# A change to a kernel

A Trainium2 kernel in raw Bass. Each change is traced through the code before it is run; then its result is given, and at the end why.

## The inputs

From the reference program:

~~~python
kernel_name = 'mk_sandwich_d2_jaxref_r8_56bda2'
~~~

The reference program's inputs, by name, type and shape:

~~~text
L0_attn_x: float32 [16, 256, 128]
L0_attn_w_qkv: float32 [128, 3072]
L0_attn_w_out: float32 [1024, 128]
L0_attn_b_out: float32 [128]
L0_ffn_sw1: float32 [128, 256]
L0_ffn_sw2: float32 [128, 256]
L0_ffn_sw3: float32 [256, 128]
L0_ffn_ew1: float32 [8, 128, 256]
L0_ffn_ew2: float32 [8, 128, 256]
L0_ffn_ew3: float32 [8, 256, 128]
L0_ffn_rw: float32 [128, 8]
L0_ffn_rb: float32 [8]
L1_attn_Wq: float32 [128, 128]
L1_attn_Wk: float32 [128, 128]
L1_attn_Wv: float32 [128, 128]
L1_attn_Wo: float32 [128, 128]
L1_attn_gw: float32 [1, 8]
L1_attn_sw: float32 [1, 8]
L1_ffn_gate_w: float32 [16, 128]
L1_ffn_gate_b: float32 [16]
L1_ffn_We1: float32 [16, 128, 64]
L1_ffn_be1: float32 [16, 64]
L1_ffn_We2: float32 [16, 64, 128]
L1_ffn_be2: float32 [16, 128]
L1_ffn_We3: float32 [16, 128, 64]
L1_ffn_be3: float32 [16, 64]
L1_ffn_ws1: float32 [128, 128]
L1_ffn_bs1: float32 [128]
L1_ffn_ws2: float32 [128, 128]
L1_ffn_bs2: float32 [128]
L1_ffn_ws3: float32 [128, 128]
L1_ffn_bs3: float32 [128]
~~~

## The kernel

This version passes the check below. Parts that the changes do not touch are left out, as marked.

~~~python
import numpy as np
import concourse.bass as bass
from concourse import mybir
from contextlib import ExitStack
F32 = mybir.dt.float32
F32R = mybir.dt.float32r
I32 = mybir.dt.int32
U32 = mybir.dt.uint32
ALU = mybir.AluOpType
ACT = mybir.ActivationFunctionType
AX = mybir.AxisListType.X
P = 128
TILES = 4
W = TILES * P
EPS = 1e-5
def at(it, per, n):
    return it * per + n
def as32(ap):
    return ap.bitcast(F32)
# ... lines 20 to 26 left out
class Chain:
    def __init__(self, eng, sem, passed, per):
        self.passed = passed
        self.eng, self.sem, self.per, self.it, self.n, self.base = eng, sem, per, 0, 0, 0
    def begin(self, it):
        self.base, self.it, self.n = self.n, it, 0
    def link(self, ins, apart=False):
        ins.then_inc(self.sem, 1)
        self.n += 1
        n = at(self.it, self.per, self.base + self.n)
        if apart:
            wait_apart(self.eng, self.sem, n, self.passed)
        else:
            self.eng.wait_ge(self.sem, n)
    def step(self, ins):
        ins.then_inc(self.sem, 1)
        self.n += 1
    def end(self):
        assert self.n == self.per, (self.n, self.per)
def row_stats(ch, tiles, stats, mean_var, var_eps, ready):
    dve = ch.eng
    for t in range(TILES):
        ins = dve.bn_stats(stats[:, t, :], tiles(t))
        if t < TILES - 1:
            ch.step(ins)
    ch.link(ins, apart=True)
    for t in range(TILES):
        ins = dve.bn_aggr(mean_var[:, t, :], stats[:, t, :])
        if t < TILES - 1:
            ch.step(ins)
    ch.link(ins)
    dve.tensor_scalar(var_eps[:, :], mean_var[:, :, 1], EPS, None, ALU.add).then_inc(ready, 1)
def inverse_std(pool, var_eps, minus_half, rstd, ready, n_ready, done):
    pool.wait_ge(ready, n_ready)
    pool.tensor_tensor(rstd[:, :], var_eps[:, :], minus_half[:, 0:TILES], ALU.pow).then_inc(done, 1)
def normalised(dve, tiles_out, tiles_in, mean_var, rstd):
    for t in range(TILES):
        ins = dve.tensor_scalar(tiles_out(t), tiles_in(t), mean_var[:, t, 0:1], rstd[:, t:t + 1],
                                ALU.subtract, ALU.mult)
    return ins
class Norms:
    def __init__(self, sb, sem, tag):
        self.stats = sb(f"{tag}_stats", [P, TILES, 6], F32)
        self.mean_var = sb(f"{tag}_mean_var", [P, TILES, 2], F32)
        self.var_eps = sb(f"{tag}_var_eps", [P, TILES], F32)
        self.rstd = sb(f"{tag}_rstd", [P, TILES], F32)
        self.branch = sb(f"{tag}_branch", [P, W], F32)
        self.y = sb(f"{tag}_y", [P, W], F32)
        self.var_ready = sem(f"{tag}_var_ready")
        self.rstd_ready = sem(f"{tag}_rstd_ready")
        self.y_ready = sem(f"{tag}_y_ready")
        self.y_transposed = sem(f"{tag}_y_transposed")
        self.yT_hi_ready = sem(f"{tag}_yT_hi_ready")
        self.yT_lo_ready = sem(f"{tag}_yT_lo_ready")
    def y_tile(self, t):
        return self.y[:, t * P:(t + 1) * P]
# ... lines 83 to 91 left out
def build(nc, a, out):
    x_in, w_qkv, w_out = a["L0_attn_x"], a["L0_attn_w_qkv"], a["L0_attn_w_out"]
    B, N, D = x_in.shape
    NT = B * N // P
    NBLK = NT // TILES
    INNER = w_out.shape[0]
    HEADS = 16
    DH = INNER // HEADS
    assert D == P and N == 2 * P and NBLK % 2 == 0
    E0, HID = a["L0_ffn_rw"].shape[1], a["L0_ffn_sw1"].shape[1]
    E1, INTER = a["L1_ffn_We1"].shape[0], a["L1_ffn_We1"].shape[2]
    ITS = NBLK // 2
    with ExitStack() as ctx:
        def sb(name, shape, dt):
            return ctx.enter_context(nc.sbuf_tensor(name, shape, dt))
        def sem(name):
            return ctx.enter_context(nc.semaphore(name))
        x = sb("x", [P, NBLK + 2, W], F32)
        delta = sb("delta", [P, NBLK + 3, W], F32)
        outT = sb("outT", [P, W], F32)
        ident = sb("ident", [P, P], F32)
        minus_half = sb("minus_half", [P, TILES], F32)
        bank = [ctx.enter_context(nc.psum_tensor(f"bank{i}", [P, W], F32)) for i in range(8)]
        b_out = sb("b_out", [P, 1], F32)
        raw0 = [sb(f"raw0_{i}", [P, (E0 + 1) * HID], F32) for i in range(2)]
        raw0_down = sb("raw0_down", [P, (E0 + 1) * HID], F32)
        raw0_router = sb("raw0_router", [P, E0], F32)
        rb = sb("rb", [P, TILES * E0], F32)
        raw1 = [sb(f"raw1_{i}", [P, (E1 + 2) * INTER], F32) for i in range(2)]
        raw1_down = sb("raw1_down", [P, (E1 + 2) * INTER], F32)
        raw1_gate = sb("raw1_gate", [E1, P], F32)
        be1 = sb("be1", [P, E1 // 2 + 1], F32)
        be3 = sb("be3", [P, E1 // 2 + 1], F32)
        be2 = sb("be2", [P, P], F32)
        bs2 = sb("bs2", [P, 1], F32)
        gate_b = sb("gate_b", [P, TILES, E1], F32)
        raw_lin = sb("raw_lin", [P, 4, P], F32)
        gw = sb("gw", [P, 1], F32)
        sw = sb("sw", [P, 1], F32)
        x_loaded = sem("x_loaded")
        attn_w_loaded = sem("attn_w_loaded")
        later_w_loaded = sem("later_w_loaded")
# ... lines 134 to 139 left out
def attention(nc, a, g):
    x, delta, ident, bank = g["x"], g["delta"], g["ident"], g["bank"]
    minus_half, b_out = g["minus_half"], g["b_out"]
    B, N, NBLK, INNER, HEADS, DH, ITS = (g[k] for k in ("B", "N", "NBLK", "INNER", "HEADS", "DH", "ITS"))
    x_loaded, attn_w_loaded, later_w_loaded = g["x_loaded"], g["attn_w_loaded"], g["later_w_loaded"]
    E0, HID, E1, INTER = g["E0"], g["HID"], g["E1"], g["INTER"]
    PAIRS = HEADS // 2
    SCALE = float(DH) ** -0.5
    ctx = ExitStack()
    with ctx:
        def sb(name, shape, dt):
            return ctx.enter_context(nc.sbuf_tensor(name, shape, dt))
        def sem(name):
# ... lines 153 to 158 stand in the diff
            def psem(name):
                return pctx.enter_context(nc.semaphore(name))
            wqkv_sb = psb("wqkv_sb", [P, 3 * INNER], F32)
            wout_sb = psb("wout_sb", [P, PAIRS, P], F32)
            wT = psb("wT", [P, 3, PAIRS, P], F32)
            ident_ready = psem("ident_ready")
            w_transposed = psem("w_transposed")
            w_copied = psem("w_copied")
# ... lines 167 to 173 stand in the diff
                h = head_of(4 * j % HEADS)
                return (A_w if j < HEADS // 4 else U_w)[k][:, h:h + 7:2, :]
# ... lines 176 to 231 stand in the diff
                    pool.wait_ge(ident_ready, 1)
                    pool.affine_select(out=ident[:, :], in_=ident[:, :], compare_op=ALU.not_equal, fill=1.0,
                                       base=0, pattern=[[-1, P]], channel_multiplier=1).then_inc(ident_ready, 1)
                    pool.memset(g["be2"][:, :], 0.0).then_inc(ident_ready, 1)
                    pool.memset(minus_half[:, :], -0.5)
# ... lines 237 to 242 stand in the diff
                    pe.wait_ge(attn_w_loaded, 48)
                    for j in range(3 * PAIRS):
                        ins = pe.transpose(bank[j // 4][:, j % 4 * P:(j % 4 + 1) * P], wqkv_sb[:, j * P:(j + 1) * P],
                                           ident[:, :])
                        if j % 4 == 3:
                            ins.then_inc(w_transposed, 1)
                    pe.wait_ge(w_copied, 3 * PAIRS // 4)
                    for j in range(2 * HEADS):
                        h = head_of(j % HEADS)
                        r = slice(DH * (h % 2), DH * (h % 2) + DH)
                        lhs, rhs = (wT[r, 0, h // 2, :], wT[r, 1, h // 2, :]) if j < HEADS else \
                            (wT[r, 2, h // 2, :], wout_sb[r, h // 2, :])
                        ins = pe.matmul(bank[j // 4][:, j % 4 * P:(j % 4 + 1) * P], lhs, rhs, start=True, stop=True)
                        if j % 4 == 3:
                            ins.then_inc(folded, 1)
                @block.scalar
                def _(act):
                    for j in range(3 * PAIRS // 4):
                        act.wait_ge(w_transposed, j + 1)
                        act.activation(wT[:, :, :, :].rearrange("p a c d -> p (a c d)")[:, j * W:(j + 1) * W],
                                       bank[j][:, :], ACT.Copy).then_inc(w_copied, 1)
                    for j in range(HEADS // 2):
                        act.wait_ge(folded, j + 1)
                        act.activation(bank_of(j, 0), bank[j][:, :].rearrange("p (h d) -> p h d", d=P), ACT.Copy,
# ... lines 267 to 303 stand in the diff
                pe.wait_ge(nb.y_ready, at(it, 2, n + 1))
                if n:
                    pe.wait_ge(delta_done, at(it, 2, n))
                for t in range(TILES):
                    ins = pe.transpose(m_bank[:, t * P:(t + 1) * P], nb.y_tile(t), ident[:, :])
                ins.then_inc(nb.y_transposed, 1)
            def project(it, h):
                if h % HEADS == 0:
                    pe.wait_ge(nb.yT_hi_ready, at(it, 2, h // HEADS + 1))
                    pe.wait_ge(nb.yT_lo_ready, at(it, 2, h // HEADS + 1))
                if h:
                    pe.wait_ge(z_hi_done, at(it, H2, h))
                    pe.wait_ge(z_lo_done, at(it, H2, h))
                y = [k[:, :] for k in yT[h // HEADS % 2]]
                product(pe, z_bank[:, :], [k[:, h % HEADS, :] for k in A_w], y).then_inc(z_done, 1)
            def scores(it, u):
                h, b = u // 2, u % 2
                if b == 0:
                    pe.wait_ge(z_hi_done, at(it, H2, h + 1))
                    pe.wait_ge(z_lo_done, at(it, H2, h + 1))
                if u >= 2:
                    pe.wait_ge(exp_done, at(it, U2, u - 1))
                keys = [k[:, b * N:(b + 1) * N] for k in yT[h // HEADS % 2]]
                for q in range(2):
                    ins = product(pe, s_bank[u % 2][:, q * N:(q + 1) * N],
                                  [k[:, b * N + q * P:b * N + (q + 1) * P] for k in z[h % 2]], keys)
                ins.then_inc(s_done, 1)
            def transpose_probs(it, u):
                pe.wait_ge(probs_ready, at(it, U2, u + 1))
                pe.wait_ge(t_hi_done, at(it, U2, u + 1))
                pe.wait_ge(t_lo_done, at(it, U2, u + 1))
# ... lines 335 to 338 left out
                ins.then_inc(t_done, 1)
            def mix(it, u):
                h, b = u // 2, u % 2
                pe.wait_ge(t_hi_done, at(it, U2, u + 3))
                pe.wait_ge(t_lo_done, at(it, U2, u + 3))
                if b == 0:
                    pe.wait_ge(c_hi_done, at(it, H2, h + 1))
                    pe.wait_ge(c_lo_done, at(it, H2, h + 1))
# ... lines 347 to 350 left out
                ins.then_inc(c_done, 1)
# ... lines 352 to 391 left out
        def _(act):
# ... lines 393 to 397 left out
            def z_hi(it, h):
# ... lines 399 to 401 left out
                act.activation(z[h % 2][0][:, :], z_bank[:, :], ACT.Copy).then_inc(z_hi_done, 1)
            def exps(it, u):
                act.wait_ge(max_done, at(it, U2, u + 1))
                if u >= 2:
                    act.wait_ge(t_done, at(it, U2, u - 1))
# ... lines 407 to 410 left out
                ins.then_inc(exp_done, 1)
            def pT_hi(it, u):
                act.wait_ge(t_done, at(it, U2, u + 1))
                act.wait_ge(c_done, at(it, U2, u + 1))
                act.activation(pT[u % 2][0][:, :], t_bank[u % 2][:, :], ACT.Copy).then_inc(t_hi_done, 1)
            def c_hi(it, h):
                act.wait_ge(c_done, at(it, U2, 2 * h + 4))
                act.wait_ge(o_done, at(it, H2, h + 1))
                act.activation(c[h % 2][0][:, :], c_bank[:, :], ACT.Copy).then_inc(c_hi_done, 1)
            act.sem_inc(t_hi_done, 2)
            act.sem_inc(c_hi_done, 1)
            act.sem_inc(outT_done, 1)
# ... lines 423 to 433 left out
            for h in range(-LEAD, 0):
                slot(0, h)
            with act.Fori(0, ITS) as it:
                for p in range(2):
                    for j in range(HEADS):
                        slot(it, HEADS * p + j)
                        if j == 8:
                            yT_hi(it, p + 1)
                    act.wait_ge(o_done, at(it, H2, HEADS * (p + 1) + 2))
                    act.wait_ge(back_done, at(it, 2, p + 1))
                    act.activation(outT[:, :], o_bank[:, :], ACT.Identity, bias=b_out[:, 0:1]).then_inc(outT_done, 1)
        @block.gpsimd
        def _(pool):
            def norm_probs(it, u):
                wait_apart(pool, inv_done, at(it, U2, u + 1), passed)
                for q in range(2):
# ... lines 450 to 463 stand in the diff
                for p in range(2):
                    for s in range(UN):
                        norm_probs(it, UN * p + s + 2 * LEAD - 1)
                        if s == 8:
                            inverse_std(pool, nb.var_eps, minus_half, nb.rstd, nb.var_ready, at(it, 2, p + 2),
                                        nb.rstd_ready)
                        if s == 13:
# ... lines 471 to 489 stand in the diff
                    .then_inc(nb.yT_lo_ready, 1)
            def z_lo(it, h):
                dve.wait_ge(z_hi_done, at(it, H2, h + 1))
                dve.tensor_tensor(z[h % 2][1][:, :], z_bank[:, :], as32(z[h % 2][0][:, :]), ALU.subtract)\
                    .then_inc(z_lo_done, 1)
            def maxima(it, u):
                dve.wait_ge(s_done, at(it, U2, u + 1))
                dve.tensor_reduce(neg_max[:, u % 2, :], s_bank[u % 2][:, :].rearrange("p (q k) -> p q k", q=2),
                                  AX, ALU.max, negate=True).then_inc(max_done, 1)
            def inverse_sums(it, u):
                dve.wait_ge(exp_done, at(it, U2, u + 1))
                dve.reciprocal(inv_sum[:, u % 2, :], row_sum[:, u % 2, :]).then_inc(inv_done, 1)
            def pT_lo(it, u):
                dve.wait_ge(t_hi_done, at(it, U2, u + 3))
                dve.tensor_tensor(pT[u % 2][1][:, :], t_bank[u % 2][:, :], as32(pT[u % 2][0][:, :]), ALU.subtract)\
                    .then_inc(t_lo_done, 1)
            def c_lo(it, h):
                dve.wait_ge(c_hi_done, at(it, H2, h + 2))
                dve.tensor_tensor(c[h % 2][1][:, :], c_bank[:, :], as32(c[h % 2][0][:, :]), ALU.subtract)\
# ... lines 509 to 517 stand in the diff
                if h >= -1:
                    pT_lo(it, 2 * h + 3)
                if h >= -2:
                    inverse_sums(it, 2 * h + 5)
                maxima(it, 2 * h + 6)
                if h >= -2:
                    pT_lo(it, 2 * h + 4)
# ... lines 525 to 528 left out
            def store(it, n):
                wait_apart(dve, back_done, at(it, 2, n + 1), passed)
                dve.tensor_copy(delta[:, it * 2 + n, :], m_bank[:, :]).then_inc(delta_done, 1)
            for h in range(-LEAD, 0):
                slot(0, h)
            with dve.Fori(0, ITS) as it:
                ch.begin(it)
                for p in range(2):
                    for j in range(HEADS):
                        slot(it, HEADS * p + j)
# ... lines 539 to 544 stand in the diff
                        if j == 8:
                            yT_lo(it, p + 1)
                ch.end()
            store(ITS, 0)
def split_weights(act, dve, pairs, hi_done, staged):
    for n, (raw, hi, lo) in enumerate(pairs):
        if act is not None:
            act.activation(hi, raw, ACT.Copy).then_inc(hi_done, 1)
        else:
            dve.wait_ge(hi_done, n + 1)
            dve.tensor_tensor(lo, raw, as32(hi), ALU.subtract).then_inc(staged, 1)
def experts(nc, a, g, layer):
    x, delta, ident, bank, minus_half = g["x"], g["delta"], g["ident"], g["bank"], g["minus_half"]
    NBLK, ITS = g["NBLK"], g["ITS"]
    E = g["E1"] if layer else g["E0"]
    LO = 32
    HALVES = 1 if layer else g["HID"] // P
    STEPS = E // 2 + 1 if layer else (E + 1) * HALVES
    SHARED = HALVES
    MAPS = (STEPS - SHARED) // HALVES
    raw = g["raw1"] if layer else g["raw0"]
    raw_down = g["raw1_down"] if layer else g["raw0_down"]
    be1, be3, be2, bs2, rb, gate_b = (g[k] for k in ("be1", "be3", "be2", "bs2", "rb", "gate_b"))
    tag = f"l{layer}e"
    NLATER = 16 * g["n_later"]
    ctx = ExitStack()
    with ctx:
        def sb(name, shape, dt):
            return ctx.enter_context(nc.sbuf_tensor(f"{tag}_{name}", shape, dt))
        def sem(name):
            return ctx.enter_context(nc.semaphore(f"{tag}_{name}"))
        up_w = [[sb(f"up{i}_{k}", [P, STEPS, P], F32R) for k in ("hi", "lo")] for i in range(2)]
        down_w = [sb(f"down_{k}", [P, STEPS, P], F32R) for k in ("hi", "lo")]
        router_w = [sb(f"router_{k}", [P, E], F32R) for k in ("hi", "lo")]
        be2_w = [sb(f"be2_{k}", [P, P], F32R) for k in ("hi", "lo")]
# ... lines 580 to 587 left out
            before = sb("before", [P, TILES, 16], F32)
            after = sb("after", [P, TILES, 16], F32)
        with ExitStack() as pctx:
            made = pctx.enter_context(nc.semaphore(f"{tag}_made"))
            hi_done = pctx.enter_context(nc.semaphore(f"{tag}_hi_done"))
# ... lines 593 to 605 left out
            with nc.Block() as block:
                @block.gpsimd
                def _(pool):
# ... lines 609 to 631 left out
                def _(pe):
                    pe.wait_ge(later_loaded(g), NLATER)
                    if layer:
                        pe.transpose(bank[0][:, 0:E], g["raw1_gate"][:, :], ident[0:E, 0:E]).then_inc(gate_transposed, 1)
                @block.scalar
                def _(act):
                    act.wait_ge(later_loaded(g), NLATER)
                    if layer:
                        act.wait_ge(gate_transposed, 1)
                        act.activation(gateT32[:, :], bank[0][:, 0:E], ACT.Copy).then_inc(gate_copied, 1)
                        act.wait_ge(gate_copied, 1)
                    split_weights(act, None, pairs, hi_done, lo_done)
                @block.vector
                def _(dve):
                    dve.wait_ge(later_loaded(g), NLATER)
                    dve.wait_ge(made, 4)
                    dve.tensor_copy(pick[:, :, :], pick32[:, :, :])
                    for t in range(TILES):
                        dve.tensor_copy(place[:, t, :], count[:, :])
                    split_weights(None, dve, pairs, hi_done, lo_done)
        nb = Norms(sb, sem, "n")
        yT = [[sb(f"yT_{k}{p}", [P, W], F32R) for k in ("hi", "lo")] for p in range(2)]
        silu = [sb(f"silu{p}", [P, W], F32) for p in range(2)]
        h = [sb(f"h{p}", [P, W], F32) for p in range(3)]
        h_w = [[sb(f"h_{k}{p}", [P, W], F32R) for k in ("hi", "lo")] for p in range(3)]
        outT = g["outT"]
        gT = [sb(f"gT{p}", [P, W], F32R) for p in range(2)]
        logit = sb("logit", [P, TILES, E], F32)
        probs = sb("probs", [P, TILES, E], F32)
# ... lines 661 to 668 left out
        a_bank, b_bank, o_bank, m_bank = bank[0:2], bank[2:4], bank[5], bank[6]
        gate_bank = (bank[4], bank[7])
        a_done, b_done, silu_done, prod_done = sem("a_done"), sem("b_done"), sem("silu_done"), sem("prod_done")
        map_done, h_done, h_hi_done, h_lo_done = sem("map_done"), sem("h_done"), sem("h_hi_done"), sem("h_lo_done")
        down_done, outT_done, back_done, delta_done = sem("down_done"), sem("outT_done"), sem("back_done"), sem("delta_done")
        logit_done = sem("logit_done")
        gate_ready, gT_done, gT_hi_ready, gT_lo_ready = sem("gate_ready"), sem("gT_done"), sem("gT_hi_ready"), sem("gT_lo_ready")
        branch_ready, x_added = sem("branch_ready"), sem("x_added")
        diff_ready, exp_ready = sem("diff_ready"), sem("exp_ready")
# ... lines 678 to 685 stand in the diff
            return k % STEPS >= SHARED
        def map_of(k):
            return k // STEPS * MAPS + (k % STEPS - SHARED) // HALVES
        def last_of(m):
            return m // MAPS * STEPS + SHARED + (m % MAPS + 1) * HALVES - 1
        logit_read = diff_ready
        @block.tensor
        def _(pe):
            def transpose_y(it, n):
                pe.wait_ge(nb.y_ready, at(it, 2, n + 1))
                if n and T_YT < T_OUT:
                    pe.wait_ge(gT_lo_ready, at(it, 2, n))
                elif n:
                    pe.wait_ge(delta_done, at(it, 2, n))
                for t in range(TILES):
                    ins = pe.transpose(m_bank[:, t * P:(t + 1) * P], nb.y_tile(t), ident[:, :])
                ins.then_inc(nb.y_transposed, 1)
            def route(it, n):
                pe.wait_ge(nb.yT_hi_ready, at(it, 2, n + 1))
                pe.wait_ge(nb.yT_lo_ready, at(it, 2, n + 1))
                for t in range(TILES):
                    ins = product(pe, m_bank[:, t * E:(t + 1) * E], [k[:, t * P:(t + 1) * P] for k in yT[n % 2]],
                                  [k[:, :] for k in router_w])
                ins.then_inc(logit_done, 1)
            def gates_across(it, n):
                pe.wait_ge(gate_ready, at(it, 2, n + 1))
                if T_YT < T_OUT and n:
                    pe.wait_ge(delta_done, at(it, 2, n))
                for t in range(TILES):
                    ins = pe.transpose(m_bank[:, t * P:(t + 1) * P], gate[:, t, :], ident[:, :])
# ... lines 716 to 782 left out
        def _(act):
# ... lines 784 to 844 left out
        def _(pool):
# ... lines 846 to 849 left out
            def rstd(it, n, second):
# ... lines 851 to 881 left out
        def _(dve):
# ... lines 883 to 893 left out
            def make_y(it, n):
                dve.wait_ge(nb.rstd_ready, at(it, 4, 2 * n + 2))
                if n:
                    dve.wait_ge(nb.y_transposed, at(it, 2, n))
                normalised(dve, nb.y_tile, lambda t: x[:, it * 2 + n, t * P:(t + 1) * P], nb.mean_var, nb.rstd)\
                    .then_inc(nb.y_ready, 1)
# ... lines 900 to 907 left out
            def gT_lo(it, n):
                dve.wait_ge(gT_hi_ready, at(it, 2, n + 1))
                lo = gT[n % 2][LO:LO + E, :]
# ... lines 911 to 1049 left out
def linear_attention(nc, a, g):
    x, delta, ident, bank, minus_half, raw = g["x"], g["delta"], g["ident"], g["bank"], g["minus_half"], g["raw_lin"]
    NBLK, ITS = g["NBLK"], g["ITS"]
# ... lines 1053 to 1057 left out
    ctx = ExitStack()
    with ctx:
        def sb(name, shape, dt):
            return ctx.enter_context(nc.sbuf_tensor(f"lin_{name}", shape, dt))
        def sem(name):
            return ctx.enter_context(nc.semaphore(f"lin_{name}"))
        proj32 = sb("proj32", [P, PROJ], F32)
        proj_w = [sb(f"proj_{k}", [P, PROJ], F32R) for k in ("hi", "lo")]
# ... lines 1066 to 1073 left out
        with nc.Block() as block:
            @block.gpsimd
            def _(pool):
                pool.memset(tri[:, :], 1.0).then_inc(made, 1)
                pool.memset(own[:, :], 1.0).then_inc(made, 1)
                pool.memset(ones[:, :], 1.0)
                pool.memset(o[1][:, :, :], 0.0)
                pool.wait_ge(made, 2)
                pool.affine_select(out=tri[:, :], in_=tri[:, :], compare_op=ALU.is_ge, fill=0.0, base=0,
                                   pattern=[[1, P]], channel_multiplier=-1)
                pool.affine_select(out=own[:, :], in_=own[:, :], compare_op=ALU.is_ge, fill=0.0, base=0,
                                   pattern=[[-d, H]], channel_multiplier=1).then_inc(made, 1)
                pool.wait_ge(made, 3)
                pool.affine_select(out=own[:, :], in_=own[:, :], compare_op=ALU.is_ge, fill=0.0, base=d - 1,
                                   pattern=[[d, H]], channel_multiplier=-1).then_inc(made, 1)
            @block.tensor
            def _(pe):
                for i in range(4):
                    ins = pe.transpose(bank[0][:, i * P:(i + 1) * P], raw[:, i, :], ident[:, :])
                ins.then_inc(folded, 1)
                pe.wait_ge(gated, 2)
                pe.matmul(bank[1][:, 0:H], raw[:, 1, :], sw_own[:, :], start=True, stop=True).then_inc(folded, 1)
            @block.vector
            def _(dve):
                dve.wait_ge(made, 4)
                dve.tensor_scalar(sw_own[:, :], own[:, :], g["sw"][:, 0:1], None, ALU.mult).then_inc(gated, 1)
                dve.tensor_scalar(proj32[:, QKV + H:], own[:, :], g["gw"][:, 0:1], None, ALU.mult).then_inc(gated, 1)
                dve.wait_ge(hi_done, 1)
                dve.tensor_tensor(proj_w[1][:, :], proj32[:, :], as32(proj_w[0][:, :]), ALU.subtract)
            @block.scalar
            def _(act):
                act.wait_ge(folded, 1)
                act.activation(proj32[:, 0:QKV], bank[0][:, 0:QKV], ACT.Copy).then_inc(copied, 1)
                act.activation(woT[:, :], bank[0][:, QKV:], ACT.Copy)
                act.wait_ge(folded, 2)
                act.activation(proj32[:, QKV:QKV + H], bank[1][:, 0:H], ACT.Copy).then_inc(copied, 1)
                act.wait_ge(copied, 2)
                act.wait_ge(gated, 2)
                act.activation(proj_w[0][:, :], proj32[:, :], ACT.Copy).then_inc(hi_done, 1)
        nb = Norms(sb, sem, "n")
        yT = [sb(f"yT_{k}", [P, W], F32R) for k in ("hi", "lo")]
# ... lines 1115 to 1127 left out
        p_bank, s_bank, m_bank, oT_bank, sum_bank = bank[0], [bank[1:3], bank[3:5]], bank[5], bank[6], bank[7]
        proj_done, proj_read, g1_ready, ln_done = sem("proj_done"), sem("proj_read"), sem("g1_ready"), sem("ln_done")
        sum_done, lc_ready, gexp_done, gc_ready = sem("sum_done"), sem("lc_ready"), sem("gexp_done"), sem("gc_ready")
        kw_ready, qg_ready, kv_ready, s_done = sem("kw_ready"), sem("qg_ready"), sem("kv_ready"), sem("s_done")
        qs_done, o_ready, oT_done, oT_ready = sem("qs_done"), sem("o_ready"), sem("oT_done"), sem("oT_ready")
        out_done, delta_done, dve_step, passed = sem("out_done"), sem("delta_done"), sem("dve_step"), sem("passed")
# ... lines 1134 to 1138 left out
        block = ctx.enter_context(nc.Block())
        @block.tensor
        def _(pe):
# ... lines 1142 to 1217 left out
        def _(act):
# ... lines 1219 to 1223 left out
            def read_projection(it, j):
# ... lines 1225 to 1229 left out
                bank = (p_bank, m_bank)[t % 2]
# ... lines 1231 to 1264 left out
        def _(pool):
            def rstd(it, n, second):
# ... lines 1267 to 1301 left out
        def _(dve):
# ... lines 1303 to 1308 left out
            def make_y(it, n):
                dve.wait_ge(nb.rstd_ready, at(it, 4, 2 * n + 2))
                if n:
                    dve.wait_ge(nb.y_transposed, at(it, 2, n))
                normalised(dve, nb.y_tile, lambda t: x[:, it * 2 + n, t * P:(t + 1) * P], nb.mean_var, nb.rstd)\
                    .then_inc(nb.y_ready, 1)
# ... lines 1315 to 1325 left out
            def weights(it, n):
                dve.wait_ge(gexp_done, at(it, 2, n + 1))
                dve.tensor_scalar(gc[n % 2][:, :, :], gexp[:, :, :], 1e-6, None, ALU.add).then_inc(gc_ready, 1)
                dve.wait_ge(gc_ready, at(it, 2, n + 1))
                ch.link(dve.scalar_tensor_tensor(out=den[:, :, :], in0=er[:, :, 0:H], scalar=1.0,
                                                 in1=gc[n % 2][:, :, :], op0=ALU.add, op1=ALU.mult))
                ch.link(dve.reciprocal(den[:, :, :], den[:, :, :]))
                ch.link(dve.tensor_tensor(den[:, :, :], den[:, :, :], qkvr[n % 2][:, :, QKV:], ALU.mult))
                dve.tensor_tensor(heads(kw[n % 2][:, :, :]), heads(qkvr[n % 2][:, :, P:2 * P]), over(den),
                                  ALU.mult).then_inc(kw_ready, 1)
            def multiply(it, j):
                n, t = j // TILES, j % TILES
                dve.wait_ge(s_done, at(it, T2, j + 5))
# ... lines 1339 to 1353 left out
            dve.sem_inc(qs_done, 2)
            dve.sem_inc(o_ready, 1)
            norm1(0, 0)()
            norm2(0, 0)
            make_y(0, 0)
# ... lines 1359 to 1361 left out
            weights(0, 0)
            norm1(0, 1)()
            norm2(0, 1)
            make_y(0, 1)
            with dve.Fori(0, ITS) as it:
                ch.begin(it)
                for p in range(2):
                    multiply(it, TILES * p)
                    yT_lo(it, p + 1)
                    rest = norm1(it, p + 2)
                    add_up(it, TILES * p)
                    multiply(it, TILES * p + 1)
                    gate_cost(it, p + 1)
                    rest()
                    add_up(it, TILES * p + 1)
# ... lines 1377 to 1384 stand in the diff
                ch.end()
def finish(nc, g, out):
    x, delta, minus_half = g["x"], g["delta"], g["minus_half"]
    NBLK = g["NBLK"]
    with ExitStack() as ctx:
        def sb(name, shape, dt):
            return ctx.enter_context(nc.sbuf_tensor(f"fin_{name}", shape, dt))
        def sem(name):
            return ctx.enter_context(nc.semaphore(f"fin_{name}"))
        stats = sb("stats", [P, NBLK, TILES, 6], F32)
        mean_var = sb("mean_var", [P, NBLK, TILES, 2], F32)
        var_eps = sb("var_eps", [P, NBLK, TILES], F32)
        rstd = sb("rstd", [P, NBLK, TILES], F32)
        branch = [sb(f"branch{i}", [P, W], F32) for i in range(2)]
        var_ready, rstd_ready, x_ready = sem("var_ready"), sem("rstd_ready"), sem("x_ready")
        out_stored, dve_step, passed = sem("out_stored"), sem("dve_step"), sem("passed")
        o = out.rearrange("b n d -> (b n) d").rearrange("(m t p) d -> m p t d", p=P, t=TILES)
        with nc.Block() as block:
            @block.vector
            def _(dve):
                ch = Chain(dve, dve_step, passed, 0)
                for m in range(NBLK):
                    row_stats(ch, lambda t: delta[:, m + 1, t * P:(t + 1) * P], stats[:, m], mean_var[:, m],
                              var_eps[:, m], var_ready)
                for m in range(NBLK):
                    dve.wait_ge(rstd_ready, m + 1)
                    ch.link(normalised(dve, lambda t: branch[m % 2][:, t * P:(t + 1) * P],
                                       lambda t: delta[:, m + 1, t * P:(t + 1) * P], mean_var[:, m], rstd[:, m]))
                    dve.tensor_tensor(x[:, m, :], x[:, m, :], branch[m % 2][:, :], ALU.add).then_inc(x_ready, 1)
            @block.gpsimd
            def _(pool):
                for m in range(NBLK):
                    inverse_std(pool, var_eps[:, m], minus_half, rstd[:, m], var_ready, m + 1, rstd_ready)
            @block.sync
            def _(sp):
                for m in range(NBLK):
                    sp.wait_ge(x_ready, m + 1)
                    sp.dma_start(o[m], x[:, m, :].rearrange("p (t d) -> p t d", t=TILES)).then_inc(out_stored, 16)
                sp.wait_ge(out_stored, 16 * NBLK)
# ... lines 1424 to 1445 left out
~~~

## The check

Each version is built for the chip and then run in the instruction-level simulator with its race detector on. The run must end, and the outputs must be finite and agree with the reference within bounds. A version can fail by a data race, a semaphore race, a deadlock, NaN or inf, wrong values, a read of memory that it has not written, or a refusal by the build. The simulator fills memory that was never written with NaN and refuses most reads of bytes that still belong to an earlier tile.

## Change 1, to the kernel above

~~~diff
--- before.py
+++ after.py
@@ -153,6 +153,51 @@
             return ctx.enter_context(nc.semaphore(name))
         A_w = [sb(f"A_{k}", [P, HEADS, P], F32R) for k in ("hi", "lo")]
         U_w = [sb(f"U_{k}", [P, HEADS, P], F32R) for k in ("hi", "lo")]
+        nb = Norms(sb, sem, "l0a")
+        y_tok = [[sb(f"y_tok_{k}{p}", [P, W], F32R) for k in ("hi", "lo")] for p in range(2)]
+        yT = [[sb(f"yT_{k}{p}", [P, W], F32R) for k in ("hi", "lo")] for p in range(2)]
+        z = [[sb(f"z_{k}{p}", [P, W], F32R) for k in ("hi", "lo")] for p in range(2)]
+        probs = [sb(f"probs{p}", [P, W], F32) for p in range(2)]
+        pT = [[sb(f"pT_{k}{p}", [P, W], F32R) for k in ("hi", "lo")] for p in range(2)]
+        c = [[sb(f"c_{k}{p}", [P, W], F32R) for k in ("hi", "lo")] for p in range(2)]
+        outT = g["outT"]
+        neg_max = sb("neg_max", [P, 2, 2], F32)
+        row_sum = sb("row_sum", [P, 2, 2], F32)
+        inv_sum = sb("inv_sum", [P, 2, 2], F32)
+        z_bank, s_bank, t_bank, c_bank, o_bank, m_bank = bank[0], bank[1:3], bank[3:5], bank[5], bank[6], bank[7]
+        z_done, z_hi_done, z_lo_done = sem("z_done"), sem("z_hi_done"), sem("z_lo_done")
+        s_done, max_done, exp_done = sem("s_done"), sem("max_done"), sem("exp_done")
+        inv_done, probs_ready = sem("inv_done"), sem("probs_ready")
+        t_done, t_hi_done, t_lo_done = sem("t_done"), sem("t_hi_done"), sem("t_lo_done")
+        c_done, c_hi_done, c_lo_done = sem("c_done"), sem("c_hi_done"), sem("c_lo_done")
+        o_done, outT_done, back_done, delta_done = sem("o_done"), sem("outT_done"), sem("back_done"), sem("delta_done")
+        y_lo_done, y_hi_done = sem("y_lo_done"), sem("y_hi_done")
+        dve_step, passed = sem("dve_step"), sem("passed")
+        UN = 2 * HEADS
+        U2, H2 = 2 * UN, 2 * HEADS
+        LEAD = 3
+        def xt(it, n):
+            return lambda t: x[:, it * 2 + n, t * P:(t + 1) * P]
+        later = []
+        xr = a["L0_attn_x"].rearrange("b n d -> (b n) d").rearrange("(m t p) d -> m p t d", p=P, t=TILES)
+        dve_chain = Chain(nc.vector, dve_step, passed, 2 * 9)
+        def stats_of(it, n):
+            row_stats(dve_chain, xt(it, n), nb.stats, nb.mean_var, nb.var_eps, nb.var_ready)
+        def make_y(it, n):
+            dve = nc.vector
+            dve.wait_ge(nb.rstd_ready, at(it, 2, n + 1))
+            if n:
+                dve.wait_ge(nb.y_transposed, at(it, 2, n))
+                dve.wait_ge(y_lo_done, at(it, 2, n))
+                dve.wait_ge(c_done, at(it, U2, UN * (n - 1) + 2))
+            normalised(dve, nb.y_tile, xt(it, n), nb.mean_var, nb.rstd).then_inc(nb.y_ready, 1)
+            dve.wait_ge(nb.y_ready, at(it, 2, n + 1))
+            dve_chain.link(dve.tensor_copy(y_tok[n % 2][0][:, :], nb.y[:, :]))
+            dve.sem_inc(y_hi_done, 1)
+        def y_lo(it, n):
+            nc.gpsimd.wait_ge(y_hi_done, at(it, 2, n + 1))
+            nc.gpsimd.tensor_tensor(y_tok[n % 2][1][:, :], nb.y[:, :], as32(y_tok[n % 2][0][:, :]), ALU.subtract)\
+                .then_inc(y_lo_done, 1)
         with ExitStack() as pctx:
             def psb(name, shape, dt):
                 return pctx.enter_context(nc.sbuf_tensor(name, shape, dt))
@@ -167,7 +212,6 @@
             folded = psem("folded")
             fold_hi = psem("fold_hi")
             fold_lo = psem("fold_lo")
-            later = []
             def head_of(j):
                 return j // 8 * 8 + j // 4 % 2 + j % 4 * 2
             def bank_of(j, k):
@@ -176,56 +220,13 @@
             with nc.Block() as block:
                 @block.sync
                 def _(sp):
+                    sp.dma_start(x[:, 0, :].rearrange("p (t d) -> p t d", t=TILES), xr[0]).then_inc(x_loaded, 16)
                     sp.dma_start(wqkv_sb[:, :], a["L0_attn_w_qkv"]).then_inc(attn_w_loaded, 16)
                     sp.dma_start(wout_sb[:, :, :],
                                  a["L0_attn_w_out"].rearrange("(c p) n -> p c n", p=P)).then_inc(attn_w_loaded, 16)
-                    xr = a["L0_attn_x"].rearrange("b n d -> (b n) d").rearrange("(m t p) d -> m p t d", p=P, t=TILES)
                     with nc.allow_non_contiguous_dma(reason="a bias column"):
                         sp.dma_start(b_out[:, :], a["L0_attn_b_out"].rearrange("(p o) -> p o", o=1))\
                             .then_inc(attn_w_loaded, 16)
-                    for m in range(NBLK):
-                        sp.dma_start(x[:, m, :].rearrange("p (t d) -> p t d", t=TILES), xr[m]).then_inc(x_loaded, 16)
-                    def column(v):
-                        return v.rearrange("(p o) -> p o", o=1)
-                    def load(dst, src):
-                        later.append(1)
-                        sp.dma_start(dst, src).then_inc(later_w_loaded, 16)
-                    with nc.allow_non_contiguous_dma(reason="bias columns"):
-                        load(g["bs2"][:, :], column(a["L1_ffn_bs2"]))
-                        load(g["be1"][:, 0:1], column(a["L1_ffn_bs1"]))
-                        load(g["be3"][:, 0:1], column(a["L1_ffn_bs3"]))
-                        load(g["be1"][:, 1:], a["L1_ffn_be1"].rearrange("(s h) i -> (h i) s", h=2))
-                        load(g["be3"][:, 1:], a["L1_ffn_be3"].rearrange("(s h) i -> (h i) s", h=2))
-                        for h in range(16):
-                            load(g["gw"][8 * h:8 * h + 8, :], a["L1_attn_gw"].rearrange("o d -> d o"))
-                            load(g["sw"][8 * h:8 * h + 8, :], a["L1_attn_sw"].rearrange("o d -> d o"))
-                    for i, n in enumerate(("1", "2")):
-                        load(g["raw0"][i][:, 0:HID], a[f"L0_ffn_sw{n}"])
-                        load(g["raw0"][i][:, HID:].rearrange("p (e h) -> p e h", e=E0),
-                             a[f"L0_ffn_ew{n}"].rearrange("e d h -> d e h"))
-                    load(g["raw0_down"][:, 0:HID].rearrange("p (j n) -> p j n", n=P),
-                         a["L0_ffn_sw3"].rearrange("(j p) n -> p j n", p=P))
-                    load(g["raw0_down"][:, HID:].rearrange("p (e n) -> p e n", n=P),
-                         a["L0_ffn_ew3"].rearrange("e h n -> (e h) n").rearrange("(e p) n -> p e n", p=P))
-                    load(g["raw0_router"][:, :], a["L0_ffn_rw"])
-                    for i, n in enumerate(("1", "3")):
-                        load(g["raw1"][i][:, 0:P], a[f"L1_ffn_ws{n}"])
-                        load(g["raw1"][i][:, P:].rearrange("p (e h) -> p e h", e=E1),
-                             a[f"L1_ffn_We{n}"].rearrange("e d h -> d e h"))
-                    load(g["raw1_down"][:, 0:P], a["L1_ffn_ws2"])
-                    load(g["raw1_down"][:, P:].rearrange("p (e n) -> p e n", n=P),
-                         a["L1_ffn_We2"].rearrange("e h n -> (e h) n").rearrange("(e p) n -> p e n", p=P))
-                    load(g["raw1_gate"][:, :], a["L1_ffn_gate_w"])
-                    sp.wait_ge(ident_ready, 3)
-                    for row in (0, 32):
-                        load(g["be2"][row:row + E1, :], a["L1_ffn_be2"])
-                    for t in range(TILES):
-                        load(g["rb"][:, t * E0:(t + 1) * E0],
-                             a["L0_ffn_rb"].rearrange("(o e) -> o e", o=1).to_broadcast([P, E0]))
-                        load(g["gate_b"][:, t, :],
-                             a["L1_ffn_gate_b"].rearrange("(o e) -> o e", o=1).to_broadcast([P, E1]))
-                    for i, n in enumerate(("Wq", "Wk", "Wv", "Wo")):
-                        load(g["raw_lin"][:, i, :], a[f"L1_attn_{n}"])
                 @block.gpsimd
                 def _(pool):
                     pool.memset(ident[:, :], 0.0).then_inc(ident_ready, 1)
@@ -237,6 +238,8 @@
                     pool.memset(x[:, NBLK:, :], 0.0)
                     pool.memset(delta[:, NBLK + 1:, :], 0.0)
                     pool.memset(g["outT"][:, :], 0.0)
+                    inverse_std(pool, nb.var_eps, minus_half, nb.rstd, nb.var_ready, 1, nb.rstd_ready)
+                    y_lo(0, 0)
                 @block.tensor
                 def _(pe):
                     pe.wait_ge(ident_ready, 2)
@@ -267,37 +270,59 @@
                                        scale=SCALE if j < HEADS // 4 else 1.0).then_inc(fold_hi, 1)
                 @block.vector
                 def _(dve):
+                    dve.wait_ge(x_loaded, 16)
+                    stats_of(0, 0)
+                    make_y(0, 0)
                     for j in range(HEADS // 2):
                         dve.wait_ge(fold_hi, j + 1)
                         dve.scalar_tensor_tensor(out=bank_of(j, 1), in0=bank[j][:, :].rearrange("p (h d) -> p h d", d=P),
                                                  scalar=SCALE if j < HEADS // 4 else 1.0, in1=as32(bank_of(j, 0)), op0=ALU.mult, op1=ALU.subtract).then_inc(fold_lo, 1)
+        block = ctx.enter_context(nc.Block())
+        @block.sync
+        def _(sp):
+            for m in range(1, NBLK):
+                sp.dma_start(x[:, m, :].rearrange("p (t d) -> p t d", t=TILES), xr[m]).then_inc(x_loaded, 16)
+            def column(v):
+                return v.rearrange("(p o) -> p o", o=1)
+            def load(dst, src):
+                later.append(1)
+                sp.dma_start(dst, src).then_inc(later_w_loaded, 16)
+            with nc.allow_non_contiguous_dma(reason="bias columns"):
+                load(g["bs2"][:, :], column(a["L1_ffn_bs2"]))
+                load(g["be1"][:, 0:1], column(a["L1_ffn_bs1"]))
+                load(g["be3"][:, 0:1], column(a["L1_ffn_bs3"]))
+                load(g["be1"][:, 1:], a["L1_ffn_be1"].rearrange("(s h) i -> (h i) s", h=2))
+                load(g["be3"][:, 1:], a["L1_ffn_be3"].rearrange("(s h) i -> (h i) s", h=2))
+                for h in range(16):
+                    load(g["gw"][8 * h:8 * h + 8, :], a["L1_attn_gw"].rearrange("o d -> d o"))
+                    load(g["sw"][8 * h:8 * h + 8, :], a["L1_attn_sw"].rearrange("o d -> d o"))
+            for i, n in enumerate(("1", "2")):
+                load(g["raw0"][i][:, 0:HID], a[f"L0_ffn_sw{n}"])
+                load(g["raw0"][i][:, HID:].rearrange("p (e h) -> p e h", e=E0),
+                     a[f"L0_ffn_ew{n}"].rearrange("e d h -> d e h"))
+            load(g["raw0_down"][:, 0:HID].rearrange("p (j n) -> p j n", n=P),
+                 a["L0_ffn_sw3"].rearrange("(j p) n -> p j n", p=P))
+            load(g["raw0_down"][:, HID:].rearrange("p (e n) -> p e n", n=P),
+                 a["L0_ffn_ew3"].rearrange("e h n -> (e h) n").rearrange("(e p) n -> p e n", p=P))
+            load(g["raw0_router"][:, :], a["L0_ffn_rw"])
+            for i, n in enumerate(("1", "3")):
+                load(g["raw1"][i][:, 0:P], a[f"L1_ffn_ws{n}"])
+                load(g["raw1"][i][:, P:].rearrange("p (e h) -> p e h", e=E1),
+                     a[f"L1_ffn_We{n}"].rearrange("e d h -> d e h"))
+            load(g["raw1_down"][:, 0:P], a["L1_ffn_ws2"])
+            load(g["raw1_down"][:, P:].rearrange("p (e n) -> p e n", n=P),
+                 a["L1_ffn_We2"].rearrange("e h n -> (e h) n").rearrange("(e p) n -> p e n", p=P))
+            load(g["raw1_gate"][:, :], a["L1_ffn_gate_w"])
+            for row in (0, 32):
+                load(g["be2"][row:row + E1, :], a["L1_ffn_be2"])
+            for t in range(TILES):
+                load(g["rb"][:, t * E0:(t + 1) * E0],
+                     a["L0_ffn_rb"].rearrange("(o e) -> o e", o=1).to_broadcast([P, E0]))
+                load(g["gate_b"][:, t, :],
+                     a["L1_ffn_gate_b"].rearrange("(o e) -> o e", o=1).to_broadcast([P, E1]))
+            for i, n in enumerate(("Wq", "Wk", "Wv", "Wo")):
+                load(g["raw_lin"][:, i, :], a[f"L1_attn_{n}"])
             g["n_later"] = len(later)
-        nb = Norms(sb, sem, "l0a")
-        y_tok = [[sb(f"y_tok_{k}{p}", [P, W], F32R) for k in ("hi", "lo")] for p in range(2)]
-        yT = [[sb(f"yT_{k}{p}", [P, W], F32R) for k in ("hi", "lo")] for p in range(2)]
-        z = [[sb(f"z_{k}{p}", [P, W], F32R) for k in ("hi", "lo")] for p in range(2)]
-        probs = [sb(f"probs{p}", [P, W], F32) for p in range(2)]
-        pT = [[sb(f"pT_{k}{p}", [P, W], F32R) for k in ("hi", "lo")] for p in range(2)]
-        c = [[sb(f"c_{k}{p}", [P, W], F32R) for k in ("hi", "lo")] for p in range(2)]
-        outT = g["outT"]
-        neg_max = sb("neg_max", [P, 2, 2], F32)
-        row_sum = sb("row_sum", [P, 2, 2], F32)
-        inv_sum = sb("inv_sum", [P, 2, 2], F32)
-        z_bank, s_bank, t_bank, c_bank, o_bank, m_bank = bank[0], bank[1:3], bank[3:5], bank[5], bank[6], bank[7]
-        z_done, z_hi_done, z_lo_done = sem("z_done"), sem("z_hi_done"), sem("z_lo_done")
-        s_done, max_done, exp_done = sem("s_done"), sem("max_done"), sem("exp_done")
-        inv_done, probs_ready = sem("inv_done"), sem("probs_ready")
-        t_done, t_hi_done, t_lo_done = sem("t_done"), sem("t_hi_done"), sem("t_lo_done")
-        c_done, c_hi_done, c_lo_done = sem("c_done"), sem("c_hi_done"), sem("c_lo_done")
-        o_done, outT_done, back_done, delta_done = sem("o_done"), sem("outT_done"), sem("back_done"), sem("delta_done")
-        y_lo_done, y_hi_done = sem("y_lo_done"), sem("y_hi_done")
-        dve_step, passed = sem("dve_step"), sem("passed")
-        UN = 2 * HEADS
-        U2, H2 = 2 * UN, 2 * HEADS
-        LEAD = 3
-        def xt(it, n):
-            return lambda t: x[:, it * 2 + n, t * P:(t + 1) * P]
-        block = ctx.enter_context(nc.Block())
         @block.tensor
         def _(pe):
             def transpose_y(it, n):
@@ -450,14 +475,8 @@
                     v = probs[u % 2][:, q * N:(q + 1) * N]
                     ins = pool.tensor_scalar(v, v, inv_sum[:, u % 2, q:q + 1], 1.0, ALU.mult, ALU.mult)
                 ins.then_inc(probs_ready, 1)
-            def y_lo(it, n):
-                pool.wait_ge(y_hi_done, at(it, 2, n + 1))
-                pool.tensor_tensor(y_tok[n % 2][1][:, :], nb.y[:, :], as32(y_tok[n % 2][0][:, :]), ALU.subtract)\
-                    .then_inc(y_lo_done, 1)
             pool.sem_inc(c_done, 2)
             pool.sem_inc(o_done, 2)
-            inverse_std(pool, nb.var_eps, minus_half, nb.rstd, nb.var_ready, 1, nb.rstd_ready)
-            y_lo(0, 0)
             for u in range(2 * LEAD - 1):
                 norm_probs(0, u)
             with pool.Fori(0, ITS) as it:
@@ -471,19 +490,7 @@
                             y_lo(it, p + 1)
         @block.vector
         def _(dve):
-            ch = Chain(dve, dve_step, passed, 2 * 9)
-            def stats_of(it, n):
-                row_stats(ch, xt(it, n), nb.stats, nb.mean_var, nb.var_eps, nb.var_ready)
-            def make_y(it, n):
-                dve.wait_ge(nb.rstd_ready, at(it, 2, n + 1))
-                if n:
-                    dve.wait_ge(nb.y_transposed, at(it, 2, n))
-                    dve.wait_ge(y_lo_done, at(it, 2, n))
-                    dve.wait_ge(c_done, at(it, U2, UN * (n - 1) + 2))
-                normalised(dve, nb.y_tile, xt(it, n), nb.mean_var, nb.rstd).then_inc(nb.y_ready, 1)
-                dve.wait_ge(nb.y_ready, at(it, 2, n + 1))
-                ch.link(dve.tensor_copy(y_tok[n % 2][0][:, :], nb.y[:, :]))
-                dve.sem_inc(y_hi_done, 1)
+            ch = dve_chain
             def yT_lo(it, n):
                 dve.wait_ge(nb.yT_hi_ready, at(it, 2, n + 1))
                 dve.tensor_tensor(yT[n % 2][1][:, :], m_bank[:, :], as32(yT[n % 2][0][:, :]), ALU.subtract)\
@@ -509,9 +516,6 @@
                     .then_inc(c_lo_done, 1)
             dve.sem_inc(t_lo_done, 2)
             dve.sem_inc(c_lo_done, 1)
-            dve.wait_ge(x_loaded, 16 * NBLK)
-            stats_of(0, 0)
-            make_y(0, 0)
             yT_lo(0, 0)
             def slot(it, h):
                 z_lo(it, h + 3)
@@ -539,6 +543,7 @@
                         if j == 1:
                             store(it, p)
                         if j == 3:
+                            dve.wait_ge(x_loaded, 16 * NBLK)
                             stats_of(it, p + 1)
                         if j == 6:
                             make_y(it, p + 1)
@@ -678,8 +683,8 @@
         dve_step, passed = sem("dve_step"), sem("passed")
         S2, M2 = 2 * STEPS, 2 * MAPS
         (T_STATS1, T_RSTD1, T_BRANCH, T_ADD, T_STATS2, T_RSTD2, T_Y, T_YT, T_ROUTE, T_GATE, T_EXP, T_GT, AHEAD) = \
-            (1, 2, 3, 4, 6, 7, 8, 0, 1, 1, 2, 6, 2) if layer else (1, 2, 3, 3, 4, 4, 5, 6, 7, 7, 11, 13, 1)
-        T_OUT = 2 if layer else 1
+            (2, 2, 3, 4, 6, 7, 8, 0, 1, 1, 2, 6, 2) if layer else (0, 2, 3, 3, 4, 4, 5, 6, 7, 7, 10, 14, 1)
+        T_OUT = 2 if layer else 2
         PARTS = 5
         block = ctx.enter_context(nc.Block())
         def gated(k):
@@ -1377,8 +1382,8 @@
                     multiply(it, TILES * p + 2)
                     gate_sum(it, p + 1)
                     norm2(it, p + 2)
+                    weights(it, p + 1)
                     add_up(it, TILES * p + 2)
-                    weights(it, p + 1)
                     multiply(it, TILES * p + 3)
                     add_up(it, TILES * p + 3)
                     make_y(it, p + 2)
~~~

### Trace

1. Hunks in order.
 - Hunk 1: `nb`, `y_tok`, `yT`, `z`, `probs`, `pT`, `c`, the small statistics tensors, the bank names, all the attention semaphores, `xt`, `later`, `xr`, `dve_chain`, `stats_of`, `make_y` and `y_lo` move above `with ExitStack() as pctx`.
 - Hunk 2: the inner `later = []` goes.
 - Hunk 3: the first block's sync queue loads x block 0, then the three attention weights. Other loads leave, with `sp.wait_ge(ident_ready, 3)`. Pool gains `inverse_std(...)` and `y_lo(0, 0)` after its memsets.
 - Hunk 4: the first block's vector queue gains `dve.wait_ge(x_loaded, 16)`, `stats_of(0, 0)`, `make_y(0, 0)`. The main block gains a sync queue with the remaining loads.
 - Hunks 5 and 6: the main block's Pool and vector queues lose those prologues; `ch = dve_chain`.
 - Hunk 7: `dve.wait_ge(x_loaded, 16 * NBLK)` enters the loop at j == 3.
 - Hunk 8: the experts' slot constants: layer 1 T_STATS1 1 to 2; layer 0 T_STATS1 1 to 0, T_EXP 11 to 10, T_GT 13 to 14, T_OUT 1 to 2.
 - Hunk 9: `weights(it, p + 1)` goes ahead of `add_up(it, TILES * p + 2)`.

2. Space. `wT` is [P, 3, PAIRS, P] with PAIRS 8, and `wqkv_sb` is [P, 3 * INNER]. The transposes take `wqkv_sb` in 3 * PAIRS slices of 128, so INNER is 1024. The temporaries are 12 + 4 + 12 = 28 KiB per partition, now live beside about 48 KiB of moved tensors and 32 KiB of `A_w` and `U_w`, or 108 KiB. The globals depend on NBLK, E0, HID, E1 and INTER, and the total is not formed here.

3. x loads. In the first block only the block 0 DMA increments `x_loaded`, so `wait_ge(x_loaded, 16)` means all 16 increments of that DMA. The other NBLK - 1 DMAs are issued in the next block. Could `stats_of(0, 1)` read block 1 early? At it 0, p 0, j 3 the queue waits for 16 * NBLK first, and `make_y(it, 1)` at j 6 follows it. `xt` is the only printed reader of x in this phase. On later trips the wait holds at once. Closed by that wait.

4. `n_later`. The line `g["n_later"] = len(later)` keeps its twelve spaces and now lies in the body of `def _(sp)`, after the last `load`. It counts every load whenever the body is traced, and `experts` is traced afterwards. Closed.

5. The removed `sp.wait_ge(ident_ready, 3)` ordered the memset of `be2` before its DMA. That memset is in the first block and the DMA now in the second. The passing kernel already carried `ident` and `minus_half` over this same block boundary with no other semaphore, so the boundary orders the two.

6. Counts on the chain. In the first block: 4 `bn_stats`, 4 `bn_aggr` and one copy in `make_y` give n = 9 with it 0. Then `begin(it)` sets base 9 and n 0. Each trip adds 2 * 9 = 18, the stated `per`, so `end()` holds. `var_ready`, `rstd_ready`, `y_ready`, `y_hi_done` and `y_lo_done` each reach 1 in the first block. The loop's first waits ask p + 2 = 2 for `var_ready`, so the numbering is kept.

7. Deadlock in the first block? The vector queue waits for x block 0, signals `var_ready`, and waits for `rstd_ready`. Pool waits only for `ident_ready` 1, its own, then `var_ready` 1. The folds of ACT and PE do not feed Pool. `y_lo` waits for `y_hi_done` 1, which comes after `make_y`'s linked copy. No cycle. PSUM is not touched by the moved instructions; legality is unchanged, since Pool reads and writes SBUF only.

8. Reads by the new Pool instruction. `inverse_std` issues `pool.tensor_tensor(rstd[:, :], var_eps[:, :], minus_half[:, 0:TILES], ALU.pow)`. `var_eps` is written on the vector queue and carried by `var_ready`. Who writes `minus_half`? `pool.memset(minus_half[:, :], -0.5)`, in this same block on this same queue, with no `then_inc`. Between them stand memsets of `x[:, NBLK:, :]`, `delta[:, NBLK + 1:, :]` and `outT`, none signalled, then `pool.wait_ge(ready, n_ready)`.

9. Does any wait imply the memset's completion? `var_ready` 1 comes from a vector `tensor_scalar` whose inputs go back to x block 0 by DMA and to the vector queue's own chain. No Pool increment enters that history. `ident_ready` 1 and 2 are attached to earlier Pool instructions: the memset of `ident`, the select, and the memset of `be2`. All of them stand ahead of the `minus_half` memset. Formerly the write and the read were in two blocks, and the boundary of step 5 stood between them; now nothing does.

10. Could queue order alone be enough? The Trainium skill's GPSIMD page says that an instruction's completion gates what waits on its semaphore and does not hold back the next Pool instruction. It also says that core k starts N+1 when it has finished its own share of N. Here writer and reader cover the same 128 partitions, so on each core the producer's share comes first; the stated stale read concerns partitions of a different core. On silicon the value is therefore probably right. The race detector's rule is another matter. The kernel's own style answers in part: the memset of `ident` and the `affine_select` on it, both Pool and both on all partitions, are separated by `pool.wait_ge(ident_ready, 1)`. Likewise `tri` and `own` use `pool.wait_ge(made, 2)` and `made` 3. The same per-core argument would apply there, yet each dependent pair has a semaphore. The pair on `minus_half` is the printed exception, so it is an unordered write and read for a detector that wants completion.

11. The neighbour `y_lo(0, 0)`: its inputs `nb.y` and `y_tok[0][0]` are ordered by `y_hi_done`, which follows the link wait. The next write of `nb.y` waits for `y_lo_done`. Clean.

12. Slot constants. For layer 0, `T_YT < T_OUT` is 6 < 2, false as before; for layer 1, 0 < 2 is unchanged. So the branches in `transpose_y` and `gates_across` keep their form. The slot bodies that use T_STATS1, T_EXP, T_GT and T_OUT are left out, so whether every queue moves consistently cannot be followed.

13. `weights` before `add_up`. It waits for `gexp_done`, then writes `gc`, `den` and `kw[(p + 1) % 2]`. `gate_sum(it, p + 1)` still precedes it, and `multiply(it, TILES * p + 2)` still precedes it with its `s_done` wait. The count of links per trip does not change. The ACT side is left out; no printed line shows a need for that `add_up` first.

14. Weighing. The first block's unsignalled `minus_half` memset and its Pool reader are the only printed pair that nothing orders, and they come first in time. The doubt is whether the detector accepts Pool's order on the same partitions; the kernel's habit of waiting there says otherwise. The unseen slot bodies and the space total are lesser doubts. The forecast is a data race on `minus_half`.

Verdict before the run: it fails with a data race (chance of passing: 34 in 100).

### Result

The version failed with a data race.

~~~text
RaceCondition: Single-core race (core 0)
READ(minus_half) without proper synchronization with prior op WRITE(minus_half) which is Pool instruction #9, but this READ is only synchronized with Pool instructions through #5.
Prior Instruction I-64 :  PL Memset out=[dt.float32@minus_half_set:[[4, 128], [1, 4]]] mode=Const constant=3204448256 
Current Instruction I-69 :  PL TensorTensor wait:S[l0a_var_ready]>=1 out=[dt.float32@l0a_rstd_set:[[4, 128], [1, 4]]] in=[dt.float32@l0a_var_eps_set:[[4, 128], [1, 4]], dt.float32@minus_half_set:[[4, 128], [1, 4]]] op=AluOpType.pow  update:S[l0a_rstd_ready]++1
~~~

## Trying a fix

Steps 8 and 9 found this: the WRITE, I-64 (Pool instruction #9), is the `minus_half` memset, and the READ, I-69, is the moved `inverse_std`, synchronised only through #5. The memset needs a counted completion and a Pool wait before the read; no other printed pair shares the slip.

~~~diff
--- before.py
+++ after.py
@@ -235,8 +235,9 @@
                                        base=0, pattern=[[-1, P]], channel_multiplier=1).then_inc(ident_ready, 1)
                     pool.memset(g["be2"][:, :], 0.0).then_inc(ident_ready, 1)
-                    pool.memset(minus_half[:, :], -0.5)
+                    pool.memset(minus_half[:, :], -0.5).then_inc(ident_ready, 1)
                     pool.memset(x[:, NBLK:, :], 0.0)
                     pool.memset(delta[:, NBLK + 1:, :], 0.0)
                     pool.memset(g["outT"][:, :], 0.0)
+                    pool.wait_ge(ident_ready, 4)
                     inverse_std(pool, nb.var_eps, minus_half, nb.rstd, nb.var_ready, 1, nb.rstd_ready)
                     y_lo(0, 0)
~~~

The memset of `minus_half` becomes the fourth and last increment of `ident_ready`, so a Pool wait for 4 counts all four and orders the write before the read. All four come from Pool ahead of that wait, so it cannot deadlock. The PE wait for 2 already tolerated a third increment from the same queue, and a fourth is alike. The unseen slot bodies of the experts remain the chief risk. Chance of passing: 77 in 100.

The patched version passed the check.

The run confirms that the patch cures the fault: the read of `minus_half` now waits for its write to complete, and no second fault appeared. It was not run on a chip. No part of the change is given up. The experts' constants and the move of `weights` passed only together with the rest.

## Why change 1 failed

The detector credits a Pool reader only with completions that a wait, an explicit drain or the boundary between two blocks has carried to it; issue order on the queue is not enough. Before the change, the boundary between the two blocks supplied that order for `minus_half`.

On a chip (not run) harm is unlikely. Both operands start at the same partition and cover 128, so each core reads only what it wrote itself. The stale read in the Trainium skill's GPSIMD page concerns another core's partitions. Only the checker is shown to object; the order within one core was not tested.

The trace in hindsight. The cause was found. Steps 8 and 9 decided it.

Step 9 is false in "`ident_ready` 1 and 2 are attached to earlier Pool instructions", since the three instructions it lists bring the semaphore to 1, 2 and 3. The conclusion stands, because all three precede the `minus_half` memset. Step 1 miscounts the hunks: the diff has eleven, its hunk 3 joins the third and fourth, and its hunk 6 joins the seventh and eighth, so its later numbers are off. Step 5 is false as to `ident`: PE had already waited for `ident_ready` 2 in the first block, so of the two only `minus_half` shows that the boundary orders a pair.

Step 10 guessed the detector's rule from the kernel's habit of waiting; the message confirms it. Steps 12 and 13 rested partly on left-out lines, and step 2 did not form its total. Reaching the simulator settles the space. The patched version keeps the slot constants and the move of `weights` and passes, so neither brought a fault that this check finds. The trace named no second fault.

To carry over. When a move puts a consumer and its producer into one block, list every write that the block boundary used to order for it, and find for each a completion that a wait or an explicit drain carries to the consumer. Include writes on the same Pool queue, because a wait on another engine's semaphore covers only that engine's own work and what it had waited for.
